# A change to a kernel

A Trainium2 kernel in raw Bass. Each change is traced through the code before it is run; then its result is given, and at the end why.

## The inputs

The reference program's inputs, by name, type and shape:

~~~text
x: float32 [32, 128, 128]
itok_B_34_63: int32 [32]
fside_Bx16xSxS_0: float32 [32, 16, 128, 128]
itok_B_6_14: int32 [32]
mask_Bx1xSxS_bk0: bool [32, 1, 128, 128]
L0_cond_W_ada: float32 [128, 256]
L0_cond_b_ada: float32 [256]
L0_cond_Wq: float32 [128, 128]
L0_cond_bq: float32 [128]
L0_cond_Wk: float32 [128, 128]
L0_cond_bk: float32 [128]
L0_cond_Wv: float32 [128, 128]
L0_cond_bv: float32 [128]
L0_cond_Wo: float32 [128, 128]
L0_cond_bo: float32 [128]
L0_cond_W1: float32 [128, 512]
L0_cond_b1: float32 [512]
L0_cond_W2: float32 [512, 128]
L0_cond_b2: float32 [128]
L0_cond_g2: float32 [128]
L0_cond_beta2: float32 [128]
L1_cond_ln_g: float32 [128]
L1_cond_ln_b: float32 [128]
L1_cond_subj_emb: float32 [32, 64]
L1_cond_hyp_w1: float32 [64, 128]
L1_cond_hyp_b1: float32 [128]
L1_cond_hyp_w2: float32 [128, 128]
L1_cond_hyp_b2: float32 [128]
L1_cond_sty_w1: float32 [128, 64]
L1_cond_sty_b1: float32 [64]
L1_cond_sty_w2: float32 [64, 256]
L1_cond_sty_b2: float32 [256]
L1_cond_router_w: float32 [128, 8]
L1_cond_exp_w1: float32 [8, 128, 512]
L1_cond_exp_b1: float32 [8, 512]
L1_cond_exp_w2: float32 [8, 512, 128]
L1_cond_exp_b2: float32 [8, 128]
~~~

## The kernel

This version passes the check below. Parts that the changes do not touch are left out, as marked.

~~~python
from contextlib import ExitStack
import numpy as np
import concourse.bass as bass
from concourse import mybir
ALU = mybir.AluOpType
ACT = mybir.ActivationFunctionType
AX = mybir.AxisListType
F32 = mybir.dt.float32
BF16 = mybir.dt.bfloat16
I32 = mybir.dt.int32
U32 = mybir.dt.uint32
U8 = mybir.dt.uint8
P = 128
NB = 32
# ... lines 15 to 17 left out
E = 8
TOPK = 2
# ... lines 20 to 25 left out
MASKED = -3.0e38
# ... lines 27 to 29 left out
ROW = 138
DEST, GATE = 136, 137
TOKENS = NB * P
REGION = TOKENS + P
MAX_TILES = TOPK * TOKENS // P + E - 1
TILES = -(-MAX_TILES // 4) * 4
NOWHERE = 4 * TOPK * TOKENS
EPS, EPS_T = 1e-5, 1e-8
# ... lines 38 to 41 left out
class At:
    def __init__(self, unit, i, c, count=None):
        self.unit, self.i, self.c = unit, i, c
        self.count = count or (NB if unit == 4 else NB // 2)
# ... lines 46 to 48 left out
    def ring(self, r):
        return self.c % r
    def turn(self, r):
        return self.i * (self.unit // r) + self.c // r
    def __bool__(self):
        return not isinstance(self.i, int) or 0 <= self.v < self.count
# ... lines 55 to 59 left out
    def batch(self, lag):
        return At(4, self.i, self.b - lag)
    def pair(self, ahead):
        return At(2, self.i, (self.b + ahead) // 2)
def wait(eng, sem, value):
    if not isinstance(value, int) or value > 0:
        eng.wait_ge(sem, value)
def wait_first(eng, *options):
    for exists, sem, value in options:
        if exists:
            wait(eng, sem, value)
            return
# ... lines 72 to 78 stand in the diff
        if after and s in after:
            after[s]()
    with eng.Fori(LOOP_FROM, LOOP_TO) as i:
        for b in range(4):
            slot(Slot(i, b))
    for s in range(4 * LOOP_TO, LAST_SLOT + 1):
# ... lines 85 to 93 left out
def build(nc, a, out, phases=3):
    ctx = ExitStack()
    with ctx:
# ... lines 97 to 102 left out
        y_scr = nc.dram_tensor("y_scr", (TOPK * TOKENS + P, P), F32, kind="Internal").ap()
        ident = sb("ident", [P, P])
        ident_b = sb("ident_b", [P, P], BF16)
        before = sb("before", [P, P], BF16)
        ones_b = sb("ones_b", [P, P], BF16)
        m_half = sb("m_half", [P, 4])
        iota_e = sb("iota_e", [P, E])
        iota_p = sb("iota_p", [P, 1])
        dest_tab = sb("dest_tab", [P, NB, TOPK])
# ... lines 112 to 176 left out
        row = sb("row", [P, 4, TOPK, ROW])
        stat_f = sb("stat_f", [P, 2, 6])
        stat_2, stat_3, stat_t = (sb(n, [P, 6]) for n in ("stat_2", "stat_3", "stat_t"))
        mv_f = sb("mv_f", [P, 2, 2, 2])
        mv_2, mv_3, mv_t = (sb(n, [P, 2, 2]) for n in ("mv_2", "mv_3", "mv_t"))
# ... lines 182 to 184 left out
        top8 = sb("top8", [P, 8])
        ix8 = sb("ix8", [P, 8], U32)
        ix_f = sb("ix_f", [P, TOPK])
        gate = sb("gate", [P, 4])
        hot = sb("hot", [P, 2, TOPK, E])
        hot_b = sb("hot_b", [P, E], BF16)
        count = sb("count", [P, E])
        pos = sb("pos", [P, E])
        pick = sb("pick", [P, TOPK, E])
        slot_f = sb("slot_f", [P, TOPK])
        slot_i = sb("slot_i", [P, 4, TOPK], I32)
        def res(n):
            return resid[:, bass.ds(n.v, 1), :].rearrange("p o d -> p (o d)")
# ... lines 198 to 202 left out
        m0, m1, m2 = bank("m0"), bank("m1"), bank("m2")
# ... lines 204 to 212 left out
        (p_xt, p_xb, p_qk, p_v, p_s, p_t, p_pv, p_den, p_ct, p_wo, p_n2, p_up, p_dn, p_zt, p_rr, p_pos) = (
            sem(n) for n in ("p_xt", "p_xb", "p_qk", "p_v", "p_s", "p_t", "p_pv", "p_den", "p_ct", "p_wo", "p_n2",
                             "p_up", "p_dn", "p_zt", "p_rr", "p_pos"))
        (a_xt, a_qk, a_exp, a_c, a_ct, a_h2, a_tanh, a_ht, a_rr, a_gate, a_hf, a_mask,
         a_part) = (
            sem(n) for n in ("a_xt", "a_qk", "a_exp", "a_c", "a_ct", "a_h2", "a_tanh", "a_ht", "a_rr", "a_gate", "a_hf",
                             "a_mask", "a_part"))
        (v_statf, v_xn, v_xb, v_v, v_part, v_s, v_ctx, v_x2, v_n2, v_u, v_gelu, v_x3, v_z, v_statt,
         v_hf, v_route, v_pos) = (
            sem(n) for n in ("v_statf", "v_xn", "v_xb", "v_v", "v_part", "v_s", "v_ctx", "v_x2", "v_n2",
                             "v_u", "v_gelu", "v_x3", "v_z", "v_statt", "v_hf", "v_route", "v_pos"))
        v_gates = sem("v_gates")
        v_mv, v_posc, v_hf3, v_rt = sem("v_mv"), sem("v_posc"), sem("v_hf3"), sem("v_rt")
        (g_rf, g_r2, g_r3, g_rt, g_sub, g_b2) = (sem(n) for n in ("g_rf", "g_r2", "g_r3", "g_rt", "g_sub", "g_b2"))
        g_rows = [sem(f"g_rows{r}") for r in range(4)]
# ... lines 228 to 244 left out
        def _(sp):
            def load(dst, src, sem_):
                sp.dma_start(dst, src).then_inc(sem_, 16)
            load(ints[:], a["ints"].rearrange("(o k) b -> o k b", o=1).broadcast_to((P, 2, NB)), c_loaded)
# ... lines 249 to 252 left out
            load(rows_bc[:], a["rows"].rearrange("(o k) d -> o k d", o=1).broadcast_to((P, 3, P)), w_loaded)
# ... lines 254 to 259 left out
            def load_x(j):
                wait(sp, v_xn, 2 * (j.v - 1))
                settle(sp, j)
                sp.dma_start(x_in[:, j.ring(2)], a["x"][bass.ds(j.v * 2, 2)].rearrange("b t d -> t b d")).then_inc(
                    x_loaded[j.ring(2)], 16)
            def load_mask(j):
                wait(sp, a_mask, j.v - 1)
                settle(sp, j)
                sp.dma_start(mask_u8[:, j.ring(2)], a["mask"][bass.ds(j.v * 2, 2)].rearrange("b q k -> q b k")).then_inc(
                    mask_loaded[j.ring(2)], 16)
            def load_bias(n):
                wait(sp, p_t, 4 * (n.v - 3))
                settle(sp, n)
                for h0 in (0, 8):
                    sp.dma_start(score[:, n.ring(4), h0:h0 + 8],
                                 a["bias"][bass.ds(n.v, 1), h0:h0 + 8].rearrange("o h q k -> q (o h) k")).then_inc(
                        bias_loaded[n.ring(4)], 16)
            def store_parts(j):
                if not isinstance(j.v, int) or j.v >= 2:
                    sp.wait_ge(stack_loaded[j.ring(2)], 16 * 12 * (j.turn(2)))
                settle(sp, j)
                sp.wait_ge(v_part, 4 * (j.v + 1))
                settle(sp, j)
# ... lines 283 to 285 left out
            def load_stack(j):
                r = j.ring(2)
                sp.wait_ge(parts_stored, 32 * (j.v + 1))
                settle(sp, j)
                wait(sp, p_s, 8 * (j.v - 1))
                settle(sp, j)
                base = r * 6 * PART
                for hh in range(2):
                    for s0, n_sl in ((0, 3), (3, 3), (6, 2)):
                        rows = slice(64 * hh + HD * s0, 64 * hh + HD * (s0 + n_sl))
                        q_src = bass.AP(tensor=part_scr.tensor, offset=base + Q_PART[s0] * PART + hh * 64 * 2 * P,
                                        ap=[[0, n_sl], [8 * 2 * P, HD], [1, 8 * 2 * P]])
                        k_src = bass.AP(tensor=part_scr.tensor, offset=base + 3 * PART + hh * 64 * 2 * P,
# ... lines 299 to 304 left out
            def load_experts():
# ... lines 306 to 310 left out
                sp.dma_start(w_e[:, :, X_B2:EXPERT],
                             a["exp_b2"].rearrange("(o e) n -> o e n", o=1).broadcast_to((P, E, P))).then_inc(e_loaded, 16)
# ... lines 313 to 330 left out
            for e in range(PADS_SP, E):
                first = sp.value_load(pad_i[0:1, e:e + 1], min_val=0, max_val=E * REGION - P)
                sp.dma_start(rows_scr[bass.ds(first, P), :], zero_row[:, :]).then_inc(z_rows_sp, 16)
            for r in range(4):
                sp.wait_ge(g_rows[r], 32 * NB // 4)
# ... lines 336 to 339 left out
            def load_rows(n):
                wait(sp, mp_t, n.v - 3)
                settle(sp, n)
                wait(sp, mv_meta, n.v - 3)
                settle(sp, n)
                first = sp.value_load(tab[0:1, 1, bass.ds(n.v, 1)], min_val=0, max_val=E * REGION - P)
                sp.dma_start(rows_in[:, n.ring(4)], rows_scr[bass.ds(first, P), :]).then_inc(rows_loaded[n.ring(4)], 16)
# ... lines 347 to 354 left out
            for c in range(4):
                for k in range(TOPK):
# ... lines 357 to 365 left out
        def _(pool):
# ... lines 367 to 373 left out
            step(nc.gpsimd.memset(ones_b[:], 1.0), 4)
            step(nc.gpsimd.affine_select(out=before[:], in_=ones_b[:], compare_op=ALU.is_gt, fill=0.0, base=0,
                                         pattern=[[1, P]], channel_multiplier=-1), 5)
            step(nc.gpsimd.memset(m_half[:], -0.5), 6)
            step(nc.gpsimd.iota(iota_e[:], pattern=[[1, E]], base=0, channel_multiplier=0,
# ... lines 379 to 381 left out
            step(nc.gpsimd.iota(dest_tab[:], pattern=[[P, NB], [TOKENS, TOPK]], base=0, channel_multiplier=1,
                                allow_small_or_imprecise_dtypes=True), 9)
            step(nc.gpsimd.iota(count[:], pattern=[[REGION, E]], base=0, channel_multiplier=0,
# ... lines 385 to 389 left out
            step(nc.gpsimd.memset(zero_row[:, DEST:DEST + 1], float(NOWHERE)), 14)
            def sub(n, half):
                pool.wait_ge(v_s, 4 * n.v + 2 * half + 2)
                h0 = 8 * half
                sl = score[:, n.ring(4), h0:h0 + 8, :]
                nc.gpsimd.tensor_tensor(sl, sl, top[:, n.ring(2), h0:h0 + 8].unsqueeze(2).broadcast_to((P, 8, P)),
                                        ALU.subtract).then_inc(g_sub, 1)
            def slot(s):
                n = s.batch(3)
                if n:
                    pool.wait_ge(v_x2, 4 * n.v + 4)
                    nc.gpsimd.tensor_tensor(rs_2[:, n.ring(2):n.ring(2) + 1], mv_2[:, n.ring(2), 1:2], m_half[:, 0:1],
                                            ALU.pow).then_inc(g_r2, 1)
                if s.batch(1):
                    sub(s.batch(1), 1)
                if n:
                    wait(pool, v_x3, 4 * (n.v - 1) + 1)
                    nc.gpsimd.tensor_tensor(x_2b[:], res(n), b2_bc, ALU.add).then_inc(g_b2, 1)
                n = s.batch(4)
                if n:
# ... lines 410 to 416 stand in the diff
                    settle(pool, n)
                    for k in range(TOPK):
# ... lines 419 to 426 stand in the diff
                    nc.gpsimd.tensor_tensor(rs_t[:, n.ring(2):n.ring(2) + 1], mv_t[:, n.ring(2), 1:2], m_half[:, 0:1],
                                            ALU.pow).then_inc(g_rt, 1)
                if not s.odd and s.pair(6):
                    j = s.pair(6)
                    pool.wait_ge(v_statf, 4 * j.v + 4)
                    nc.gpsimd.tensor_tensor(rs_f[:, j.ring(2)], mv_f[:, j.ring(2), :, 1], m_half[:, 0:2],
# ... lines 433 to 443 left out
            for k in range(8):
                step(nc.gpsimd.memset(bass.AP(tensor=v_pad, offset=k * 8 * VW + HD,
# ... lines 446 to 448 left out
            for e in range(PADS_POOL):
                nc.gpsimd.indirect_dma_start(rows_scr[:, :], bass.IndirectOffsetOnAxis(ap=pad_i[:, e:e + 1], axis=0),
                                             zero_row[:, :], None).then_inc(z_rows, 16)
            def tile_slot(s):
                n = s.tile(3)
                if n:
                    pool.wait_ge(ma_y, n.v + 1)
                    settle(pool, n)
                    nc.gpsimd.indirect_dma_start(
                        y_scr[:, :], bass.IndirectOffsetOnAxis(ap=dest_i[:, n.ring(4):n.ring(4) + 1], axis=0),
                        y_g[:, n.ring(4)], None, bounds_check=TOPK * TOKENS - 1,
# ... lines 460 to 462 left out
        def _(act):
# ... lines 464 to 470 left out
            once(nc.scalar.activation(shift[:], m1[:, 0:NB], ACT.Identity, bias=cols[:, C_BADA_H:C_BADA_H + 1]))
# ... lines 472 to 492 left out
            def slot(s):
# ... lines 494 to 499 left out
                if n:
                    act.wait_ge(p_rr, n.v + 1)
                    wait(act, g_rows[n.ring(4)], 32 * n.turn(4))
                    nc.scalar.activation(row[:, n.ring(4), :, 0:P + E],
                                         m0[:, 0:P + E].unsqueeze(1).broadcast_to((P, TOPK, P + E)),
                                         ACT.Copy).then_inc(a_rr, 1)
# ... lines 506 to 508 left out
                if not s.odd and s.pair(4):
# ... lines 510 to 514 left out
                    for b in range(2):
                        nc.scalar.activation(x_t[:, j.ring(2), b * P:(b + 1) * P], m0[:, b * P:(b + 1) * P],
                                             ACT.Identity, bias=shift[:, bass.ds(j.v * 2 + b, 1)],
                                             scale=scale1[:, bass.ds(j.v * 2 + b, 1)]).then_inc(a_xt, 1)
                if s.odd and s.pair(3):
# ... lines 520 to 523 left out
                    nc.scalar.activation(qk_f[:, 0:2 * P], m0[:, 0:2 * P], ACT.Identity,
                                         bias=cols[:, C_BQ:C_BQ + 1], scale=float(HD) ** -0.5).then_inc(a_qk, 1)
# ... lines 526 to 531 left out
                if n:
                    act.wait_ge(p_n2, n.v + 1)
                    wait(act, p_up, n.v)
                    nc.scalar.activation(h_2[:], m2[:, 0:P], ACT.Identity, bias=cols[:, C_BETA2:C_BETA2 + 1],
                                         scale=cols[:, C_G2:C_G2 + 1]).then_inc(a_h2, 1)
                if p:
                    exps(p, 1)
                n = s.batch(2)
                if n:
# ... lines 541 to 546 stand in the diff
                    wait(act, v_gelu, n.v)
                    nc.scalar.activation(up_t[:], m2[:, :].rearrange("p (c t) -> p c t", c=NCH), ACT.Tanh,
                                         scale=0.851).then_inc(a_tanh, 1)
                n = s.batch(5)
                if n:
                    act.wait_ge(v_hf, n.v + 1)
                    wait(act, p_rr, n.v)
                    nc.scalar.activation(h_f[:], h_t[:, n.ring(2)], ACT.Identity, bias=coef[:, 2:3],
                                         scale=coef[:, 0:1]).then_inc(a_hf, 1)
                if p:
                    exps(p, 2)
                n = s.batch(4)
                if n:
# ... lines 560 to 569 stand in the diff
                    wait(act, p_s, 8 * (j.v - 1))
                    nc.scalar.activation(mask_b[:, j.ring(2)], mask_u8[:, j.ring(2)], ACT.Copy,
                                         scale=MASKED).then_inc(a_mask, 1)
                if p:
                    exps(p, 3)
            all_slots(act, slot, {-3: style_1, -2: style_2, -1: style_3, 0: style_4, 1: style_5})
            act.wait_ge(t_tab, 2)
            for e in range(PADS_POOL, PADS_SP):
                first = act.value_load(pad_i[0:1, e:e + 1], min_val=0, max_val=E * REGION - P)
                act.dma_start(rows_scr[bass.ds(first, P), :], zero_row[:, :]).then_inc(z_rows_act, 16)
            act.wait_ge(t_tab, TAB_STEPS)
            def tile_slot(s):
# ... lines 582 to 595 left out
                if n:
                    act.wait_ge(mv_y, n.v + 1)
                    wait(act, y_out[n.ring(4)], 16 * n.turn(4))
                    nc.scalar.activation(y_g[:, n.ring(4)], y_b[:, n.ring(2)], ACT.Copy,
                                         scale=gate_m[:, n.ring(4):n.ring(4) + 1]).then_inc(ma_y, 1)
            all_tiles(act, tile_slot)
        @block.vector
        def _(dve):
# ... lines 604 to 608 left out
            def stats_f(j, between=()):
                r = j.ring(2)
                dve.wait_ge(x_loaded[r], 16 * (j.turn(2) + 1))
                settle(dve, j)
# ... lines 613 to 615 left out
                settle(dve, j)
# ... lines 617 to 622 left out
                nc.vector.tensor_scalar(mv_f[:, r, :, 1], mv_f[:, r, :, 1], EPS, None, ALU.add).then_inc(v_statf, 2)
# ... lines 624 to 627 left out
            once(nc.vector.tensor_scalar(pre[:, 0], pre[:, 0], 0.01, 4000.0, ALU.mult, ALU.mult))
            once(nc.vector.tensor_scalar(pre[:, 1], pre[:, 0], cols[:, C_FREQ:C_FREQ + 1], None, ALU.mult))
# ... lines 630 to 634 left out
            once(nc.vector.tensor_scalar(pre[:, 2], pre[:, 1], 1.0 / two_pi, cols[:, C_PHASE:C_PHASE + 1],
                                         ALU.mult, ALU.add))
            once(nc.vector.tensor_scalar(pre[:, 2], pre[:, 2], magic, magic, ALU.add, ALU.subtract))
            once(nc.vector.scalar_tensor_tensor(pre[:, 3], pre[:, 2], -c1, pre[:, 1], ALU.mult, ALU.add))
            once(nc.vector.scalar_tensor_tensor(pre[:, 4], pre[:, 2], -c2, pre[:, 3], ALU.mult, ALU.add))
            once(nc.vector.scalar_tensor_tensor(pre[:, 3], pre[:, 2], -c3, pre[:, 4], ALU.mult, ALU.add))
            dve.wait_ge(pre_dve, 8)
            nc.vector.tensor_scalar(pre[:, 2], cols[:, C_PHASE:C_PHASE + 1].broadcast_to((P, NB)), two_pi, None,
                                    ALU.mult).then_inc(dve_const, 1)
            dve.wait_ge(dve_const, 1)
            nc.vector.tensor_tensor(pre[:, 4], pre[:, 3], pre[:, 2], ALU.add).then_inc(dve_const, 1)
# ... lines 646 to 649 left out
            once(nc.vector.tensor_scalar(scale1[:], m0[:, 0:NB], cols[:, C_BADA_S:C_BADA_S + 1], 1.0,
                                         ALU.add, ALU.add))
            once(nc.vector.tensor_scalar(cols[:, C_BQ:C_BQ + 1], cols[:, C_BQ:C_BQ + 1], float(HD) ** -0.5, None,
                                         ALU.mult))
            once(nc.vector.tensor_scalar(pre[0:NB, 2], ints[0:NB, 1], iota_p[0:NB, 0:1], None, ALU.is_equal))
# ... lines 655 to 662 left out
            def style_4():
                dve.wait_ge(pre_pe, 7)
                style(nc.vector.tensor_scalar(gamma[:, :, 0], t_ps[0][:, 0:NB], cols[:, C_SB2G:C_SB2G + 1], None,
                                              ALU.add))
                style(nc.vector.tensor_scalar(pre[:, 0], gamma[:, :, 0], -1.0, None, ALU.mult))
                style(nc.vector.tensor_tensor(pre[:, 1], pre[:, 0], gamma[:, :, 0], ALU.min))
            def style_5():
                dve.wait_ge(pre_act, 9)
                style(nc.vector.scalar_tensor_tensor(gamma[:, :, 0], gamma[:, :, 0], 0.0, pre[:, 11],
                                                     ALU.max, ALU.add))
                style(nc.vector.tensor_scalar(gamma[:, :, 0], gamma[:, :, 0], EPS_T, None, ALU.add))
                style(nc.vector.tensor_scalar(gamma[:, :, 1], gamma[:, :, 0], -1.0, None, ALU.mult))
            def norm_f(j):
# ... lines 676 to 678 left out
                for b in range(2):
                    nc.vector.tensor_scalar(x_n[:, b], x_in[:, r, b], mv_f[:, r, b, 0:1], rs_f[:, r, b:b + 1],
                                            ALU.subtract, ALU.mult).then_inc(v_xn, 1)
            def scores(n, c, *between):
                between = list(between) + [None] * (4 - len(between))
                if n:
                    if c == 0:
                        dve.wait_ge(bias_loaded[n.ring(4)], 32 * (n.turn(4) + 1))
                        wait(dve, g_sub, 2 * (n.v - 1))
                    dve.wait_ge(p_s, 4 * n.v + c + 1)
                    settle(dve, n)
                for k, step in enumerate(between):
                    if n:
                        h = 4 * c + k
                        ins = nc.vector.tensor_tensor_reduce(
                            score[:, n.ring(4), h, :], s_ps[c % 2][:, k * P:(k + 1) * P], score[:, n.ring(4), h, :],
                            1.0, -3.4e38, ALU.add, ALU.max, top[:, n.ring(2), h:h + 1])
                        if k == 3:
                            ins.then_inc(v_s, 1)
                    if step:
                        step()
            def stats(n, src, st, mv, eps, s_, k):
                if not n:
                    return ()
                def first():
                    if k == 4:
                        dve.wait_ge(s_, k * n.v + 1)
                        settle(dve, n)
                    nc.vector.bn_stats(st[:], src).then_inc(s_, 1)
                def second():
                    dve.wait_ge(s_, k * n.v + k - 2)
                    settle(dve, n)
                    nc.vector.bn_aggr(mv[:, n.ring(2)], st[:]).then_inc(s_, 1)
                def third():
                    dve.wait_ge(s_, k * n.v + k - 1)
                    nc.vector.tensor_scalar(mv[:, n.ring(2), 1:2], mv[:, n.ring(2), 1:2], eps, None,
                                            ALU.add).then_inc(s_, 1)
                return first, second, third
# ... lines 717 to 722 left out
            def b1_part(k):
# ... lines 724 to 727 left out
                    make(nc.vector.memset(sel[:], 0.0))
                src = b1_f[rows]
                for m in range(k):
                    make(nc.vector.tensor_copy(b1_t[rows, m], src))
                    make(nc.vector.tensor_tensor(b1_r[rows, m], src, b1_t[rows, m], ALU.subtract))
                    src = b1_r[rows, m]
# ... lines 734 to 743 stand in the diff
                    dve.wait_ge(g_b2, n.v + 1)
# ... lines 745 to 769 stand in the diff
                    c9 = m1[:, 0:2 * VW].rearrange("p (h c) -> p h c", c=VC)
                    nc.vector.reciprocal(r_den[:], c9[:, :, HD]).then_inc(v_ctx, 1)
                    dve.wait_ge(v_ctx, 2 * n.v + 1)
# ... lines 773 to 796 stand in the diff
                    nc.vector.tensor_tensor(resid[:, bass.ds(j.v * 2, 2), :],
                                            m0[:, 0:2 * P].rearrange("p (b d) -> p b d", b=2),
                                            bo_bc.unsqueeze(1).broadcast_to((P, 2, P)), ALU.add).then_inc(v_xb, 1)
                if s.odd and s.pair(1):
                    j = s.pair(1)
                    dve.wait_ge(p_v, j.v + 1)
                    if isinstance(j.v, int) and j.v == 0:
                        dve.wait_ge(const_ready, CONSTS)
                    for b in range(2):
                        r = (2 * j.c + b) % 4
                        wait(dve, p_pv, 4 * (j.v * 2 + b - 3))
                        dst = bass.AP(tensor=v_pad, offset=r * 2 * 8 * VW,
                                      ap=[[4 * 2 * 8 * VW, P], [8 * VW, 2], [VW + VC, 8], [1, HD]])
                        nc.vector.tensor_tensor(dst, m0[:, b * P:(b + 1) * P].rearrange("p (t h d) -> p t h d", t=2, d=HD),
                                                bv_bc.rearrange("p (t h d) -> p t h d", t=2, d=HD),
                                                ALU.add).then_inc(v_v, 1)
                n = s.batch(5)
                if n:
                    r = n.ring(2)
                    dve.wait_ge(g_rt, n.v + 1)
                    b_n = beta[:, bass.ds(n.v, 1)]
                    wait(dve, a_hf, n.v)
                    nc.vector.tensor_tensor(coef[:, 0:2], gamma[:, bass.ds(n.v, 1), :].rearrange("p o k -> p (o k)"),
                                            rs_t[:, r:r + 1].broadcast_to((P, 2)), ALU.mult).then_inc(v_hf3, 1)
                    dve.wait_ge(v_hf3, n.v + 1)
                    nc.vector.scalar_tensor_tensor(coef[:, 2:3], mv_t[:, r, 0:1], coef[:, 1:2], b_n,
                                                   ALU.mult, ALU.add).then_inc(v_hf, 1)
                n = s.batch(4)
                if n:
                    dve.wait_ge(g_r3, n.v + 1)
                    wait(dve, p_zt, n.v)
                    nc.vector.tensor_scalar(z_3[:], res(n), mv_3[:, n.ring(2), 0:1],
# ... lines 829 to 861 stand in the diff
                    wait(dve, p_dn, n.v)
                    nc.vector.scalar_tensor_tensor(act_1[:], up_t[:], 1.0,
                                                   m2[:, :].rearrange("p (c t) -> p c t", c=NCH),
                                                   ALU.add, ALU.mult).then_inc(v_gelu, 1)
                if s.odd and s.pair(5):
                    norm_f(s.pair(5))
                if s.odd and s.pair(3):
# ... lines 869 to 871 left out
                    nc.vector.tensor_tensor(qk_r[:], qk_f[:], flat[0], ALU.subtract).then_inc(v_part, 2)
                n = s.batch(2)
                if n:
                    dve.wait_ge(p_wo, n.v + 1)
                    nc.vector.tensor_tensor(res(n), m1[:, 0:P], res(n),
                                            ALU.add).then_inc(v_x2, 1)
                scores(s.batch(0), 3, *(stats(n, res(n), stat_2, mv_2, EPS, v_x2, 4) if n else ()))
                if s.odd and s.pair(3):
# ... lines 880 to 882 left out
                    nc.vector.tensor_tensor(flat[2], qk_r[:], flat[1], ALU.subtract).then_inc(v_part, 1)
                n = s.batch(4)
                if n:
                    dve.wait_ge(a_ht, n.v + 1)
                    settle(dve, n)
                chain = list(stats(n, h_t[:, n.ring(2)], stat_t, mv_t, EPS_T, v_statt, 3)) if n else []
# ... lines 889 to 894 left out
            def tile_rounding():
                dve.wait_ge(const_ready, 11)
                nc.vector.tensor_scalar(base_e[:], base_e[:], 0.5 - 0.5 / P, None, ALU.add).then_inc(dve_const, 1)
# ... lines 898 to 905 left out
            dve.wait_ge(v_pos, 2 * NB)
            dve.wait_ge(const_ready, 12)
            table(V.tensor_scalar(pad_f[:], count[:], iota_p[:, 0:1], None, ALU.add))
            table(V.tensor_copy(pad_i[:], pad_f[:]))
            table(V.scalar_tensor_tensor(run[:, 0, 4:], count[:], 1.0 / P, base_e[:], ALU.mult, ALU.add))
            table(V.tensor_scalar(run[:, 0, 4:], run[:, 0, 4:], magic, magic, ALU.add, ALU.subtract))
            for k in range(3):
                table(V.tensor_tensor(run[:, k + 1, 4:], run[:, k, 4:], run[:, k, 4 - 2 ** k:4 + E - 2 ** k], ALU.add))
            table(V.tensor_scalar(past[:, 1], run[:, 0, 4:], -float(P), float(REGION), ALU.mult, ALU.add))
            table(V.tensor_scalar(past[:, 0, 0:E - 1], run[:, 3, 4:3 + E], iota_p[:, 0:1], None, ALU.is_le))
            table(V.tensor_reduce(tc[:, 0:1], past[:, 0, 0:E - 1], AX.X, ALU.add))
            table(V.tensor_tensor(past[:, 2, 0:E - 1], past[:, 0, 0:E - 1], past[:, 1, 0:E - 1], ALU.mult))
            table(V.tensor_reduce(tc[:, 1:2], past[:, 2, 0:E - 1], AX.X, ALU.add))
            table(V.scalar_tensor_tensor(tc[:, 2:3], iota_p[:], float(P), tc[:, 1:2], ALU.mult, ALU.add))
            table(V.tensor_tensor(tc[:, 3:4], tc[:, 2:3], count[:, E - 1:E], ALU.min))
# ... lines 921 to 924 left out
            def fetch_expert(n):
                e = dve.value_load(tab[0:1, 0, bass.ds(n.v, 1)], min_val=0, max_val=E - 1)
                wait(dve, mv_y, n.v - 3)
                nc.vector.tensor_copy(w_now[n.ring(4)], w_e[:, bass.ds(e, 1), :].rearrange("p o f -> p (o f)")).then_inc(
                    mv_w, 1)
            fetch_expert(At(4, 0, 0, TILES))
            def tile_slot(s):
# ... lines 932 to 934 left out
                if n:
                    dve.wait_ge(mp_dn, n.v + 1)
                    wait(dve, ma_y, n.v - 1)
                    nc.vector.tensor_tensor(y_b[:, n.ring(2)], [m0, m1][n.ring(2)][:, 0:P],
                                            w_now[n.ring(4)][:, X_B2:EXPERT], ALU.add).then_inc(mv_y, 1)
                n = s.tile(0)
                if n:
                    r = n.ring(4)
                    dve.wait_ge(rows_loaded[r], 16 * (n.turn(4) + 1))
                    wait(dve, y_out[r], 16 * n.turn(4))
                    nc.vector.tensor_copy(dest_i[:, r:r + 1], rows_in[:, r, DEST:DEST + 1])
                    nc.vector.tensor_copy(gate_m[:, r:r + 1], rows_in[:, r, GATE:GATE + 1]).then_inc(mv_meta, 1)
            all_tiles(dve, tile_slot)
            for c in range(4):
                dve.wait_ge(y_loaded[c], 32)
                for k in range(TOPK):
                    nc.vector.tensor_tensor(resid[:, 8 * c:8 * c + 8, :], resid[:, 8 * c:8 * c + 8, :],
                                            score[:, c, 8 * k:8 * k + 8, :], ALU.add).then_inc(summed, 1)
                    dve.wait_ge(summed, 2 * c + k + 1)
        @block.tensor
        def _(pe):
            mm = nc.tensor.matmul
            pe.wait_ge(c_loaded, 16 * N_C)
            pe.wait_ge(pre_act, 2)
            mm(m0[:, 0:NB], w_ada[:, 0:P], pre[:, 6], start=True, stop=True).then_inc(pre_pe, 1)
            mm(m1[:, 0:NB], w_ada[:, P:2 * P], pre[:, 6], start=True, stop=True).then_inc(pre_pe, 1)
            pe.wait_ge(w_loaded, 16 * N_W)
            pe.wait_ge(pre_dve, 12)
            mm(c_ps[0:64, 0:NB], subj[:], pre[0:NB, 2], start=True, stop=True).then_inc(pre_pe, 1)
            def style_1():
                pe.wait_ge(style_dve, 1)
                mm(t_ps[0][:, 0:NB], hyp_w1, pre[0:64, 3], start=True, stop=True).then_inc(pre_pe, 1)
            def style_2():
                pe.wait_ge(pre_act, 4)
                mm(t_ps[1][:, 0:NB], hyp_w2, pre[:, 7], start=True, stop=True).then_inc(pre_pe, 1)
            def style_3():
                pe.wait_ge(pre_act, 5)
                mm(c_ps[0:64, 0:NB], sty_w1, pre[:, 8], start=True, stop=True).then_inc(pre_pe, 1)
                pe.wait_ge(const_ready, 18)
            def style_4():
                pe.wait_ge(pre_act, 6)
                mm(t_ps[0][:, 0:NB], sty_w2[:, 0:P], pre[0:64, 9], start=True, stop=True).then_inc(pre_pe, 1)
                mm(t_ps[1][:, 0:NB], sty_w2[:, P:2 * P], pre[0:64, 9], start=True, stop=True).then_inc(pre_pe, 1)
# ... lines 978 to 980 left out
            def scores(n, c):
                j_r, b = (n.c // 2) % 2, n.c % 2
                if c == 0:
                    pe.wait_ge(stack_loaded[j_r], 16 * 12 * (n.i + n.c // 4 + 1))
                    pe.wait_ge(a_mask, n.i * 2 + n.c // 2 + 1)
                wait(pe, v_s, 4 * n.v + c - 1)
                ps = s_ps[c % 2]
                mm(ps[:, :], ident_b[:], mask_b[:, j_r, b].unsqueeze(1).broadcast_to((P, 4, P)), start=True, stop=False,
                   skip_group_check=True)
                for k in range(2):
                    pr = 2 * c + k
                    ins = mm(ps[:, k * 2 * P:(k + 1) * 2 * P], q_st[:, j_r, pr, b * P:(b + 1) * P],
                             k_st[:, j_r, :, pr, b * P:(b + 1) * P], start=False, stop=True,
                             skip_group_check=True)
                ins.then_inc(p_s, 1)
            def turn(n, c):
                if c % 2 == 0:
                    pe.wait_ge(g_sub, 2 * n.v + c // 2 + 1)
                wait(pe, a_exp, 4 * n.v + c - 1)
                for k in range(4):
                    ins = pe.transpose(t_ps[c % 2][:, k * P:(k + 1) * P], score[:, n.ring(4), 4 * c + k, :], ident[:])
                ins.then_inc(p_t, 1)
            def values(n, c):
# ... lines 1004 to 1007 left out
                for k in range(4):
                    h = 4 * c + k
                    ins = mm(c_ps[0:VW, (h // 8) * P:(h // 8 + 1) * P], v_pad[:, n.ring(4), h // 8, h % 8, :],
                             prob[:, c % 2, k * P:(k + 1) * P], start=(h % 8 == 0), stop=(h % 8 == 7))
                ins.then_inc(p_pv, 1)
            def slot(s):
                n, p = s.batch(0), s.batch(1)
                if p:
                    turn(p, 0)
                if n:
                    scores(n, 0)
                rr6 = (s.batch(6), a_rr, s.batch(6).v + 1)
# ... lines 1020 to 1027 left out
                if s.odd and s.pair(3):
                    j = s.pair(3)
                    pe.wait_ge(a_xt, 2 * j.v + 2)
                    wait_first(pe, rr6, zt5, (True, v_xb, s.pair(3).v + 1))
                    mm(m0[:, 0:2 * P], w_q, x_t[:, j.ring(2)], start=True, stop=True)
                    mm(m0[:, 2 * P:4 * P], w_k, x_t[:, j.ring(2)], start=True, stop=True).then_inc(p_qk, 1)
# ... lines 1034 to 1040 stand in the diff
                if p:
                    values(p, 0)
                if s.batch(3):
                    d = s.batch(3)
                    pe.wait_ge(v_n2, d.v + 1)
                    wait(pe, v_x3, 4 * (d.v - 1) + 1)
                    pe.transpose(m2[:, 0:P], n_2[:], ident[:]).then_inc(p_n2, 1)
                if p:
                    turn(p, 1)
                if n:
                    scores(n, 1)
# ... lines 1052 to 1056 left out
                    ins.then_inc(p_xb, 1)
                if s.odd and s.pair(1):
                    j = s.pair(1)
                    wait_first(pe, (s.pair(3), a_qk, 2 * s.pair(3).v + 2), rr6, zt5)
                    for b in range(2):
                        ins = mm(m0[:, b * P:(b + 1) * P], x_t[:, j.ring(2), b * P:(b + 1) * P], w_v,
# ... lines 1063 to 1070 stand in the diff
                    pe.wait_ge(a_h2, d.v + 1)
                    mm(m2[:, :], b1_p[:], sel[:].rearrange("p c t -> p (c t)"), start=True, stop=False,
                       skip_group_check=True)
                    for c in range(NCH):
                        ins = mm(m2[:, c * P:(c + 1) * P], w_1[:, c * P:(c + 1) * P], h_2[:], start=False, stop=True,
                                 skip_group_check=True)
# ... lines 1077 to 1079 left out
                if p:
                    turn(p, 2)
                if n:
                    scores(n, 2)
                if s.batch(4):
                    d = s.batch(4)
                    pe.wait_ge(v_z, d.v + 1)
                    wait_first(pe, (not s.odd and s.pair(4), v_xb, s.pair(4).v + 1),
                               (s.odd and s.pair(1), v_v, 2 * s.pair(1).v + 2), rr6, zt5)
                    pe.transpose(m0[:, 0:P], z_3[:], ident[:]).then_inc(p_zt, 1)
# ... lines 1090 to 1095 stand in the diff
                if p:
                    turn(p, 3)
                if n:
                    scores(n, 3)
                if s.batch(5):
                    d = s.batch(5)
                    pe.wait_ge(a_hf, d.v + 1)
# ... lines 1103 to 1114 stand in the diff
                    for c in range(NCH):
                        ins = mm(m2[:, 0:P], act_1[:, c], w_2[:, c], start=(c == 0), stop=(c == NCH - 1))
                    ins.then_inc(p_dn, 1)
                if p:
                    values(p, 3)
            all_slots(pe, slot, {-3: style_1, -2: style_2, -1: style_3, 0: style_4,
                                 2: lambda: pe.wait_ge(b1_ready, B1_STEPS)})
            pe.wait_ge(t_tab, TAB_STEPS - 1)
            mm(c_ps[0:1, 0:P], tc[:, 0:1], ident[:], start=True, stop=True)
            mm(c_ps[0:1, P:2 * P], tc[:, 3:4], ident[:], start=True, stop=True).then_inc(mp_tab, 1)
            pe.wait_ge(t_tab, TAB_STEPS)
            pe.wait_ge(e_loaded, 16 * N_E)
            def tile_slot(s):
                n = s.tile(1)
                if n:
# ... lines 1130 to 1132 left out
                    for c in range(NCH):
                        ins = mm(s_ps[n.ring(2)][:, c * P:(c + 1) * P], w_now[n.ring(4)][:, X_W1 + c * P:X_W1 + (c + 1) * P],
# ... lines 1135 to 1137 left out
                if n:
                    pe.wait_ge(rows_loaded[n.ring(4)], 16 * (n.turn(4) + 1))
# ... lines 1140 to 1142 left out
                if n:
                    pe.wait_ge(ma_relu, n.v + 1)
                    wait(pe, mv_y, n.v - 1)
                    for c in range(NCH):
                        ins = mm([m0, m1][n.ring(2)][:, 0:P], hid[:, n.ring(2), c],
# ... lines 1148 to 1190 left out
~~~

## The check

Each version is built for the chip and then run in the instruction-level simulator with its race detector on. The run must end, and the outputs must be finite and agree with the reference within bounds. A version can fail by a data race, a semaphore race, a deadlock, NaN or inf, wrong values, a read of memory that it has not written, or a refusal by the build. The simulator fills memory that was never written with NaN and refuses most reads of bytes that still belong to an earlier tile. The race detector takes semaphore waits and drains, with what follows from them, as order. Queue order serves between TensorE's matmuls and transposes, except in the row-tile case below; on another engine it does not order a compute instruction's write after an earlier compute instruction's read, whatever the distance. It also counts as data races, when nothing orders them, two engines on one PSUM bank and 32-partition quadrant, reads included; two matmuls from different row tiles of one tiling mode into one bank and quadrant; and two Pool instructions in which different Q7 cores both read or both write the same 16 partitions, the cores being counted from each operand's start partition. A wait on an engine's compute instruction covers its earlier compute instructions. Most reads of SBUF or PSUM bytes last written under another tensor's name are refused, padding included.

## Change 1, to the kernel above

~~~diff
--- before.py
+++ after.py
@@ -72,7 +72,7 @@
 def settle(eng, n):
     if not isinstance(n.i, int):
         eng.nop(nofuse=True)
-FIRST_SLOT, LOOP_FROM, LOOP_TO, LAST_SLOT = -4, 2, 6, 38
+FIRST_SLOT, LOOP_FROM, LOOP_TO, LAST_SLOT = -4, 2, 6, 37
 def all_slots(eng, slot, after=None):
     for s in range(FIRST_SLOT, 4 * LOOP_FROM):
         slot(Slot(s // 4, s % 4))
@@ -410,7 +410,9 @@
                     pool.wait_ge(v_x3, 4 * n.v + 4)
                     nc.gpsimd.tensor_tensor(rs_3[:, n.ring(2):n.ring(2) + 1], mv_3[:, n.ring(2), 1:2], m_half[:, 0:1],
                                             ALU.pow).then_inc(g_r3, 1)
-                n = s.batch(7)
+                if s.batch(0):
+                    sub(s.batch(0), 0)
+                n = s.batch(6)
                 if n:
                     pool.wait_ge(v_gates, 2 * n.v + 2)
                     pool.wait_ge(v_pos, 2 * n.v + 2)
@@ -419,8 +421,6 @@
                         nc.gpsimd.indirect_dma_start(
                             rows_scr[:, :], bass.IndirectOffsetOnAxis(ap=slot_i[:, n.ring(4), k:k + 1], axis=0),
                             row[:, n.ring(4), k, :], None).then_inc(g_rows[n.ring(4)], 16)
-                if s.batch(0):
-                    sub(s.batch(0), 0)
                 n = s.batch(4)
                 if n:
                     pool.wait_ge(v_statt, 3 * n.v + 3)
@@ -541,6 +541,10 @@
                     act.wait_ge(p_ct, n.v + 1)
                     wait(act, p_wo, n.v)
                     nc.scalar.activation(ctx_t[:], m1[:, 0:P], ACT.Copy).then_inc(a_ct, 1)
+                n = s.batch(6)
+                if n:
+                    act.wait_ge(v_route, 3 * n.v + 2)
+                    nc.scalar.activation(gate[:, 1:2], gate[:, 0:1], ACT.Tanh, scale=0.5).then_inc(a_gate, 1)
                 n = s.batch(3)
                 if n:
                     act.wait_ge(p_up, n.v + 1)
@@ -560,10 +564,6 @@
                     act.wait_ge(p_zt, n.v + 1)
                     nc.scalar.activation(h_t[:, n.ring(2)], m0[:, 0:P], ACT.Identity, bias=cols[:, C_LNB:C_LNB + 1],
                                          scale=cols[:, C_LNG:C_LNG + 1]).then_inc(a_ht, 1)
-                n = s.batch(6)
-                if n:
-                    act.wait_ge(v_route, 3 * n.v + 2)
-                    nc.scalar.activation(gate[:, 1:2], gate[:, 0:1], ACT.Tanh, scale=0.5).then_inc(a_gate, 1)
                 if s.odd and s.pair(1):
                     j = s.pair(1)
                     act.wait_ge(mask_loaded[j.ring(2)], 16 * (j.turn(2) + 1))
@@ -734,10 +734,6 @@
                 make(nc.vector.tensor_copy(b1_p[rows], src))
                 make(nc.vector.tensor_copy(sel[rows], ident_b[rows, rows].unsqueeze(2).broadcast_to((NCH, NCH, P))))
             def slot(s):
-                n = s.batch(7)
-                if n:
-                    dve.wait_ge(p_pos, n.v + 1)
-                    nc.vector.tensor_tensor(pos[:], m1[:, 0:E], count[:], ALU.add).then_inc(v_posc, 1)
                 n = s.batch(4)
                 if n:
                     dve.wait_ge(p_dn, n.v + 1)
@@ -745,25 +741,51 @@
                     wait(dve, v_z, n.v)
                     nc.vector.scalar_tensor_tensor(res(n), m2[:, 0:P], 0.5,
                                                    x_2b[:], ALU.mult, ALU.add).then_inc(v_x3, 1)
-                n = s.batch(7)
-                if n:
-                    dve.wait_ge(v_posc, 5 * n.v + 1)
-                    nc.vector.tensor_tensor(count[:], m1[:, E:2 * E], count[:], ALU.add).then_inc(v_pos, 1)
                 n = s.batch(4)
-                scores(s.batch(0), 0, *(stats(n, res(n), stat_3, mv_3, EPS, v_x3, 4) if n else ()))
+                first, second, third = stats(n, res(n), stat_3, mv_3, EPS, v_x3, 4) if n else (None, None, None)
+                n = s.batch(6)
+                if n:
+                    lg = row[:, n.ring(4), 0, P:P + E]
+                    def largest(n=n, lg=lg, also=first):
+                        if also:
+                            also()
+                        dve.wait_ge(a_rr, n.v + 1)
+                        settle(dve, n)
+                        nc.vector.max(top8[:], lg).then_inc(v_rt, 1)
+                    def find(n=n, lg=lg, also=second):
+                        if also:
+                            also()
+                        dve.wait_ge(v_rt, 4 * n.v + 1)
+                        settle(dve, n)
+                        nc.vector.max_index(ix8[:], top8[:], lg).then_inc(v_rt, 1)
+                        wait(dve, a_gate, n.v)
+                        nc.vector.tensor_tensor(gate[:, 0:1], top8[:, 1:2], top8[:, 0:1],
+                                                ALU.subtract).then_inc(v_route, 2)
+                    def to_float(n=n, also=third):
+                        if also:
+                            also()
+                        dve.wait_ge(v_rt, 4 * n.v + 2)
+                        nc.vector.tensor_copy(ix_f[:], ix8[:, 0:TOPK]).then_inc(v_rt, 1)
+                    def one_hot(n=n):
+                        dve.wait_ge(v_rt, 4 * n.v + 3)
+                        nc.vector.tensor_tensor(hot[:, n.ring(2)], ix_f[:].unsqueeze(2).broadcast_to((P, TOPK, E)),
+                                                iota_e[:].unsqueeze(1).broadcast_to((P, TOPK, E)),
+                                                ALU.is_equal).then_inc(v_rt, 1)
+                    scores(s.batch(0), 0, largest, find, to_float, one_hot)
+                else:
+                    scores(s.batch(0), 0, first, second, third)
                 n = s.batch(3)
                 if n:
                     dve.wait_ge(g_r2, n.v + 1)
                     wait(dve, p_n2, n.v)
                     nc.vector.tensor_scalar(n_2[:], res(n), mv_2[:, n.ring(2), 0:1],
                                             rs_2[:, n.ring(2):n.ring(2) + 1], ALU.subtract, ALU.mult).then_inc(v_n2, 1)
-                n = s.batch(7)
-                if n:
-                    dve.wait_ge(a_gate, n.v + 1)
-                    wait(dve, g_rows[n.ring(4)], 32 * n.turn(4))
-                    for k in range(TOPK):
-                        nc.vector.tensor_scalar(row[:, n.ring(4), k, GATE:GATE + 1], gate[:, 1:2], k - 0.5, 0.5,
-                                                ALU.mult, ALU.add).then_inc(v_gates, 1)
+                n = s.batch(6)
+                if n:
+                    dve.wait_ge(v_rt, 4 * n.v + 4)
+                    wait(dve, p_pos, n.v)
+                    nc.vector.tensor_tensor(hot_b[:], hot[:, n.ring(2), 0], hot[:, n.ring(2), 1],
+                                            ALU.add).then_inc(v_route, 1)
                 n = s.batch(2)
                 if n:
                     dve.wait_ge(p_den, n.v + 1)
@@ -773,24 +795,7 @@
                     wait(dve, p_ct, n.v)
                     nc.vector.tensor_tensor(ctx_n[:].rearrange("p (h d) -> p h d", d=HD), c9[:, :, 0:HD],
                                             r_den[:].unsqueeze(2).broadcast_to((P, H, HD)), ALU.mult).then_inc(v_ctx, 1)
-                n = s.batch(7)
-                if n:
-                    hot_n = hot[:, n.ring(2)]
-                    def pick_rows(n=n, hot_n=hot_n):
-                        nc.vector.tensor_tensor(pick[:], hot_n, pos[:].unsqueeze(1).broadcast_to((P, TOPK, E)),
-                                                ALU.mult).then_inc(v_posc, 1)
-                    def sum_rows(n=n):
-                        dve.wait_ge(v_posc, 5 * n.v + 2)
-                        nc.vector.tensor_reduce(slot_f[:], pick[:], AX.X, ALU.add).then_inc(v_posc, 1)
-                    def put_dest(n=n):
-                        nc.vector.tensor_copy(row[:, n.ring(4), :, DEST],
-                                              dest_tab[:, bass.ds(n.v, 1), :]).then_inc(v_posc, 2)
-                    def put_rows(n=n):
-                        dve.wait_ge(v_posc, 5 * n.v + 5)
-                        nc.vector.tensor_copy(slot_i[:, n.ring(4)], slot_f[:]).then_inc(v_pos, 1)
-                    scores(s.batch(0), 1, pick_rows, sum_rows, put_dest, put_rows)
-                else:
-                    scores(s.batch(0), 1)
+                scores(s.batch(0), 1)
                 if not s.odd and s.pair(4):
                     j = s.pair(4)
                     dve.wait_ge(p_xb, j.v + 1)
@@ -829,33 +834,35 @@
                                             rs_3[:, n.ring(2):n.ring(2) + 1], ALU.subtract, ALU.mult).then_inc(v_z, 1)
                 n = s.batch(6)
                 if n:
-                    lg = row[:, n.ring(4), 0, P:P + E]
-                    dve.wait_ge(a_rr, n.v + 1)
-                    settle(dve, n)
-                    nc.vector.max(top8[:], lg).then_inc(v_rt, 1)
-                    def find(n=n, lg=lg):
-                        dve.wait_ge(v_rt, 4 * n.v + 1)
-                        settle(dve, n)
-                        nc.vector.max_index(ix8[:], top8[:], lg).then_inc(v_rt, 1)
-                        wait(dve, a_gate, n.v)
-                        nc.vector.tensor_tensor(gate[:, 0:1], top8[:, 1:2], top8[:, 0:1],
-                                                ALU.subtract).then_inc(v_route, 2)
-                    def to_float(n=n):
-                        dve.wait_ge(v_rt, 4 * n.v + 2)
-                        nc.vector.tensor_copy(ix_f[:], ix8[:, 0:TOPK]).then_inc(v_rt, 1)
-                    def one_hot(n=n):
-                        dve.wait_ge(v_rt, 4 * n.v + 3)
-                        nc.vector.tensor_tensor(hot[:, n.ring(2)], ix_f[:].unsqueeze(2).broadcast_to((P, TOPK, E)),
-                                                iota_e[:].unsqueeze(1).broadcast_to((P, TOPK, E)),
-                                                ALU.is_equal).then_inc(v_rt, 1)
-                    def both_hot(n=n):
-                        dve.wait_ge(v_rt, 4 * n.v + 4)
-                        wait(dve, p_pos, n.v)
-                        nc.vector.tensor_tensor(hot_b[:], hot[:, n.ring(2), 0], hot[:, n.ring(2), 1],
-                                                ALU.add).then_inc(v_route, 1)
-                    scores(s.batch(0), 2, find, to_float, one_hot, both_hot)
+                    dve.wait_ge(p_pos, n.v + 1)
+                    nc.vector.tensor_tensor(pos[:], m1[:, 3 * P:3 * P + E], count[:], ALU.add).then_inc(v_posc, 1)
+                    dve.wait_ge(v_posc, 5 * n.v + 1)
+                    nc.vector.tensor_tensor(count[:], m1[:, 3 * P + E:3 * P + 2 * E], count[:], ALU.add).then_inc(v_pos, 1)
+                n = s.batch(6)
+                if n:
+                    hot_n = hot[:, n.ring(2)]
+                    def pick_rows(n=n, hot_n=hot_n):
+                        nc.vector.tensor_tensor(pick[:], hot_n, pos[:].unsqueeze(1).broadcast_to((P, TOPK, E)),
+                                                ALU.mult).then_inc(v_posc, 1)
+                    def sum_rows(n=n):
+                        dve.wait_ge(v_posc, 5 * n.v + 2)
+                        nc.vector.tensor_reduce(slot_f[:], pick[:], AX.X, ALU.add).then_inc(v_posc, 1)
+                    def put_dest(n=n):
+                        nc.vector.tensor_copy(row[:, n.ring(4), :, DEST],
+                                              dest_tab[:, bass.ds(n.v, 1), :]).then_inc(v_posc, 2)
+                    def put_rows(n=n):
+                        dve.wait_ge(v_posc, 5 * n.v + 5)
+                        nc.vector.tensor_copy(slot_i[:, n.ring(4)], slot_f[:]).then_inc(v_pos, 1)
+                    scores(s.batch(0), 2, pick_rows, sum_rows, put_dest, put_rows)
                 else:
                     scores(s.batch(0), 2)
+                n = s.batch(6)
+                if n:
+                    dve.wait_ge(a_gate, n.v + 1)
+                    wait(dve, g_rows[n.ring(4)], 32 * n.turn(4))
+                    for k in range(TOPK):
+                        nc.vector.tensor_scalar(row[:, n.ring(4), k, GATE:GATE + 1], gate[:, 1:2], k - 0.5, 0.5,
+                                                ALU.mult, ALU.add).then_inc(v_gates, 1)
                 n = s.batch(3)
                 if n:
                     dve.wait_ge(a_tanh, n.v + 1)
@@ -1034,7 +1041,7 @@
                 if s.batch(2):
                     d = s.batch(2)
                     pe.wait_ge(a_c, d.v + 1)
-                    wait_first(pe, (s.batch(7), v_pos, 2 * s.batch(7).v + 1), (s.batch(3), v_x2, 4 * s.batch(3).v + 1))
+                    wait_first(pe, (s.batch(3), v_x2, 4 * s.batch(3).v + 1))
                     for t in range(2):
                         ins = pe.transpose(m1[:, t * VW:(t + 1) * VW], ctx_u[:, t * P:(t + 1) * P], ident[0:VW, 0:VW])
                     ins.then_inc(p_den, 1)
@@ -1063,8 +1070,13 @@
                                  start=True, stop=True)
                     ins.then_inc(p_v, 1)
                 if s.batch(2):
-                    d = s.batch(2)
-                    pe.wait_ge(v_ctx, 2 * d.v + 2)
+                    pe.wait_ge(v_ctx, 2 * s.batch(2).v + 2)
+                if s.batch(6):
+                    d = s.batch(6)
+                    pe.wait_ge(v_route, 3 * d.v + 3)
+                    mm(m1[:, 3 * P:3 * P + E], before[:], hot_b[:], start=True, stop=True)
+                    mm(m1[:, 3 * P + E:3 * P + 2 * E], ones_b[:], hot_b[:], start=True, stop=True).then_inc(p_pos, 1)
+                if s.batch(2):
                     pe.transpose(m1[:, 0:P], ctx_n[:], ident[:]).then_inc(p_ct, 1)
                 if s.batch(3):
                     d = s.batch(3)
@@ -1090,6 +1102,8 @@
                 if s.batch(2):
                     d = s.batch(2)
                     pe.wait_ge(a_ct, d.v + 1)
+                    if s.batch(6):
+                        pe.wait_ge(v_pos, 2 * s.batch(6).v + 1)
                     mm(m1[:, 0:P], ctx_t[:], w_o, start=True, stop=True).then_inc(p_wo, 1)
                 if p:
                     values(p, 2)
@@ -1103,12 +1117,6 @@
                     wait_first(pe, (s.batch(4), a_ht, s.batch(4).v + 1), rr6)
                     pe.transpose(m0[:, 0:P], h_f[:], ident[:])
                     mm(m0[:, P:P + E], h_f[:], w_r, start=True, stop=True).then_inc(p_rr, 1)
-                if s.batch(6):
-                    d = s.batch(6)
-                    pe.wait_ge(v_route, 3 * d.v + 3)
-                    wait_first(pe, (s.batch(2), v_x2, 4 * s.batch(2).v + 1), (s.batch(7), v_pos, 2 * s.batch(7).v + 1))
-                    mm(m1[:, 0:E], before[:], hot_b[:], start=True, stop=True)
-                    mm(m1[:, E:2 * E], ones_b[:], hot_b[:], start=True, stop=True).then_inc(p_pos, 1)
                 if s.batch(3):
                     d = s.batch(3)
                     pe.wait_ge(v_gelu, d.v + 1)
~~~

### Trace

1. The hunks, in order.
- `LAST_SLOT` goes from 38 to 37.
- Pool: `sub(s.batch(0), 0)` moves ahead of the row scatter, and the scatter's lag goes from 7 to 6 (`v_gates`, `v_pos`, `g_rows`, `slot_i`, `row`).
- ACT: the gate `Tanh` (`gate`, `v_route`, `a_gate`) moves to just after the `ctx_t` copy.
- DVE: the `pos` and `count` adds leave the head of the slot. `largest/find/to_float/one_hot` are merged into `scores(…, 0)` with the `stat_3` steps. The `hot_b` add takes the place of the gate writes.
- DVE: `pick_rows…put_rows` leave `scores(…, 1)`. The `pos` and `count` adds now follow `v_z`, at lag 6, reading `m1[:, 3P:3P+2E]`. The picks go into `scores(…, 2)` and the gate writes follow.
- PE: the `p_den` transposes lose the `v_pos` option.
- PE: the two `p_pos` matmuls move between the `v_ctx` wait and the `p_ct` transpose and write `m1[:, 384:400]`.
- PE: the `p_wo` matmul gains a wait on `v_pos`.
- PE: the old `p_pos` block goes, with its waits on `v_x2` and `v_pos`.

2. Slot range. The deepest printed lag is now 6. Slot 37 gives `batch(6)` = 31, the last of `NB` = 32. The first routing slot is 6 (n = 0), which is unrolled, since the loop covers slots 8 to 23. After slot 37, `v_pos` = 64 = `2 * NB`, and each `g_rows[r]` = 8 × 32 = 256 = `32 * NB // 4`. The counts agree with the constants.

3. Semaphore counts per batch. `v_rt` gets 1 each from max, max_index, copy and is_equal, 4 in all. `v_route` gets 2 + 1 = 3. `v_posc` gets 1 + 1 + 1 + 2 = 5 and `v_pos` gets 1 + 1 = 2. `v_gates` gets 2. For n = 0 the waits are `v_rt` 1, 2, 3, 4 and `v_posc` 1, 2, 5; for n = 10 they are 41 to 44 and 51, 52, 55. `v_x3` still receives 1 + 3, because `first`, `second` and `third` are called through `also`. In slots 36 and 37 they are `None` and skipped.

4. Can the new order hang? Slot 6 on DVE:
- `largest` needs `a_rr` ≥ 1. ACT's row copy waits on `p_rr`; the lines that set its lag (494 to 499) are left out.
- `hot_b` needs `v_rt` ≥ 4 and no `p_pos` wait for n = 0, and brings `v_route` to 3.
- PE waits on `v_ctx` ≥ 10 and `v_route` ≥ 3. Both are issued on DVE before `scores(…, 1)`, and neither needs a later PE instruction.
- PE's `p_wo` needs `v_pos` ≥ 1. DVE reaches the count add after `p_s` (c = 1), `p_xb`, `g_rt`, `g_r3` and `p_pos`. The PE increments among these precede `p_wo`. `g_r3` comes on Pool before `sub(…, 0)` and the scatter.
- Pool's scatter waits on `v_gates` ≥ 2, which follows `scores(…, 2)` and `a_gate` ≥ 1. PE's `turn(p, 2)` needs `sub(s.batch(1), 1)`, issued earlier on Pool.
- `g_rt` comes after the scatter but is consumed only in the next slot.

The printed lines hold no cycle.

5. Legality and extent. Columns 384 to 399 of `m1` are bytes 1536 to 1599 of a partition, inside 2 KiB. `m1` comes from `bank("m1")` as one tensor. Each new add has one PSUM input and an SBUF output. Both ranges are written with `start=True` before `p_pos` rises, so the reads find written data.

6. Do the moved `p_pos` matmuls collide with earlier users of `m1`? DVE's `c9` reads are covered by `pe.wait_ge(v_ctx, 2 * s.batch(2).v + 2)`. The previous slot's `pos`, `count` and `p_wo` reads lie before the `hot_b` add on DVE, so `v_route` ≥ 3d+3 covers them, also in slots 34 to 37 where `batch(2)` is gone. ACT's previous `ctx_t` copy is covered by the `a_ct` wait before the previous `p_wo`. The removed waits are replaced.

7. The `p_den` transposes without `v_pos`. They wait on `v_x2` ≥ 4·batch(3)+1, the `p_wo` read of the previous slot, which DVE issues after that slot's `pos` and `count` adds. A wait on that instruction covers the earlier ones, so the option was not needed.

8. What follows the `p_pos` matmuls on PE? The next instruction is `pe.transpose(m1[:, 0:P], ctx_n[:], ident[:]).then_inc(p_ct, 1)`, with no wait between. `p_pos` rises on the second matmul, before that transpose. DVE runs `dve.wait_ge(p_pos, n.v + 1)` and then `tensor_tensor(pos[:], m1[:, 3 * P:3 * P + E], count[:], ALU.add)`. Is that read ordered with the transpose? Slot 6 has n = 0 and `batch(2)` = 4, and the transpose brings `p_ct` to 5. DVE's waits up to the read:
- `wait(dve, p_ct, n.v)` is 4, the transpose of slot 5.
- `p_s` ≥ 26 (batch 6, c = 1) and `p_xb` are incremented on PE before the `v_ctx` wait. In odd slots `p_v` is too.
- `a_hf` ≥ 1, `g_rt` ≥ 2 and `p_zt` ≥ 2 come from slot 5 or earlier.
- `g_r3` ≥ 3 comes from Pool, whose printed waits in the slot are on DVE semaphores only.
- `p_pos` ≥ 1 ends one instruction short.

None reaches `p_ct` = 5. In the other direction, PE's last waits before the transpose are on `v_ctx` and `v_route`, both earlier on DVE than the `pos` add. The new `v_pos` wait stands later, before `p_wo`. Both accesses span 128 partitions, so all four quadrants are shared. The Trainium skill, "PSUM — Partial Sum Buffer", states that two engines on one bank and quadrant collide even at disjoint columns, and that the guard must be by bank and quadrant, not by address. The TensorE write and the VectorE read are unordered.

9. The same bank and ACT. `activation(ctx_t[:], m1[:, 0:P], ACT.Copy)` waits on `p_ct` ≥ 5 and `p_wo` ≥ 4. `p_wo` = 4 belongs to slot 5, so it carries nothing about slot 6's `v_pos`. DVE's first wait on a later ACT instruction is `a_gate` ≥ 1, after both adds. The ScalarE read and the two VectorE reads are also unordered, and the check counts reads against reads. The pattern repeats in slot 16 (n = 10, `p_ct` = 15) and up to slot 33 (n = 27, `batch(2)` = 31). Slots 34 to 37 have no transpose or copy and are free of it.

10. Remaining places.
- `gate[:, 0:1]` is rewritten after `wait(dve, a_gate, n.v)`. ACT's write of `gate[:, 1:2]` waits on `v_route` ≥ 3n+2, which covers the gate reads of batch n−1.
- `hot_b` is rewritten after `p_pos` ≥ n.
- `pick_rows` reads `pos` after `v_posc` ≥ 5n+1.
- `put_dest` and `put_rows` precede DVE's own `g_rows` wait, but `a_rr` ≥ n+1 carries ACT's `g_rows[n.ring(4)]` wait.
- The scatter waits on `v_pos` and `v_gates` ≥ 2n+2, which cover `slot_i`, `DEST` and `GATE`.
- `p_wo` is kept off DVE's reads by `v_pos` ≥ 2n+1.

11. Weighing. Counts, extents and the absence of a cycle hold on the printed lines. The fault is bank `m1`. From slot 6 on, DVE's `pos` read of columns 384 to 391 has no order with PE's `p_ct` transpose into columns 0 to 127. The `pos` and `count` reads also have none with ACT's `ctx_t` copy. The missing order follows from the waits themselves and is the same on every schedule. The forecast is a data race, a PSUM bank conflict on `m1`, first met in slot 6.

Verdict before the run: it fails with a data race (chance of passing: 7 in 100).

### Result

The version failed with a data race.

~~~text
PsumBankConflict: PSUM bank conflict (core 0): DVE READ(m1) and the earlier PE WRITE(m1) both use PSUM bank 6, partitions 0-31, and nothing orders them: the earlier instruction is PE instruction #356 and engine DVE is only synchronized with PE instructions through #355.
Prior Instruction I-6255 :  PE Matmult out=[dt.float32@m1_set:[[512, 128], [1, 128]]] in=[dt.float32@ident_set:[[128, 128], [1, 128]], dt.float32@ctx_n_set:[[128, 128], [1, 128]]] start_tensor_calc=True stop_tensor_calc=True is_transpose=True tile_size=(128, 128) tile_position=(0, 0)  update:S[p_ct]++1
Current Instruction I-3245 : DVE TensorTensor wait:S[p_pos]>=1 out=[dt.float32@pos_set:[[8, 128], [1, 8]]] in=[dt.float32@m1_set+384:[[512, 128], [1, 8]], dt.float32@count_set:[[8, 128], [1, 8]]] op=AluOpType.add  update:S[v_posc]++1
~~~

## Trying a fix

Steps 8 and 9 found this fault. PE instruction #356 is the `p_ct` transpose; DVE reaches only #355, the second `p_pos` matmul. Step 9 adds ACT's read of `m1`. The repair must put both DVE adds after the `ctx_t` copy; one wait on `a_ct` also covers the transpose.

~~~diff
--- before.py
+++ after.py
@@ -835,4 +835,6 @@
                 n = s.batch(6)
                 if n:
+                    if s.batch(2):
+                        dve.wait_ge(a_ct, s.batch(2).v + 1)
                     dve.wait_ge(p_pos, n.v + 1)
                     nc.vector.tensor_tensor(pos[:], m1[:, 3 * P:3 * P + E], count[:], ALU.add).then_inc(v_posc, 1)
~~~

In slot 6 `a_ct` >= 5 follows the copy, which waited on `p_ct` >= 5, so both `m1` accesses precede the adds; `v_pos` already holds back `p_wo`. Slots 34 to 37 need no wait. The new risk is a cycle, but the printed waits ahead of the `ctx_t` copy need only DVE work issued before the adds. The left-out ACT lines likely hold no later need. A second hidden race weighs more than a deadlock. Chance of passing: 83 in 100.

The patched version passed the check.

The run confirms that with the `a_ct` wait every check passes, with no deadlock; the patched version was not run on a chip. The patch cures the fault and keeps the change whole. It gives up the overlap of the two DVE adds, and of the DVE work queued behind them, with ACT's `ctx_t` copy. The forecast guessed at left-out ACT lines and said so. The try was too strict in saying that both adds must come after the `ctx_t` copy. On the printed lines, a TensorE wait on `v_pos` ahead of the `p_ct` transpose would instead put both adds before the transpose and the copy; that was not run.

## Why change 1 failed

The deciding rule stands in the message and in the Trainium skill, "PSUM — Partial Sum Buffer": two engines must be ordered by bank and quadrant, not by address. The two agree.

In the passing kernel these matmuls came late in the slot, and the next `m1` write, the `p_den` transposes, waited on `(s.batch(7), v_pos, 2 * s.batch(7).v + 1)`.

A chip would be harmed where the accesses overlap: the same page reports a collision error and wrong reads even at disjoint columns (not run on a chip).

The trace in hindsight. Step 8 decided it, and the message confirms it. Step 4 rested on left-out lines for the lag of ACT's row copy, and steps 8 and 9 could not see ACT's and PE's left-out waits; the message settles that none of them orders the reported pair. Step 5 inferred one bank from `bank("m1")`; the message confirms bank 6 with 512 columns a partition. The patched version supports the counts and the absence of a cycle in the simulator. No run reported the pair of step 9 or tested it alone; the wait on `a_ct` orders it together with the reported pair.

To carry over. When a matmul result is moved into spare columns of a PSUM bank already in use, list every access to that bank in the same quadrants. The producer and the reader must each be ordered with every such access from another engine; for the reader this includes the instruction that directly follows the producer on TensorE.
